# A change to a kernel

A Trainium2 kernel in Tile for eight cores. Each change is traced through the code before it is run; then its result is given, and at the end why.

## The inputs

From the reference program:

~~~python
kernel_name = 'mk_seq_preln_d2_jaxref_r8_9f8cfd'
~~~

The reference program's inputs, by name, type and shape, before any split over the cores:

~~~text
L0_attn_x: bfloat16 [4, 512, 256]
L0_attn_q_kernel: bfloat16 [16, 256, 128]
L0_attn_kv_kernel: bfloat16 [2, 8, 256, 128]
L0_attn_out_kernel: bfloat16 [16, 128, 256]
L0_attn_q_norm_scale: bfloat16 [128]
L0_attn_k_norm_scale: bfloat16 [128]
L0_ffn_gate_w: bfloat16 [16, 256]
L0_ffn_w1: bfloat16 [16, 352, 256]
L0_ffn_w2: bfloat16 [16, 256, 176]
L0_ffn_shared_w1: bfloat16 [704, 256]
L0_ffn_shared_w2: bfloat16 [256, 352]
L1_attn_Wq: bfloat16 [256, 256]
L1_attn_Wk: bfloat16 [256, 256]
L1_attn_Wv: bfloat16 [256, 256]
L1_attn_Wo: bfloat16 [256, 256]
L1_attn_bo: bfloat16 [256]
L1_ffn_w1: bfloat16 [1024, 256]
L1_ffn_b1: bfloat16 [1024]
L1_ffn_w2: bfloat16 [256, 1024]
L1_ffn_b2: bfloat16 [256]
~~~

## The kernel

This version passes the check below. Parts that the changes do not touch are left out, as marked.

~~~python
import math
import ml_dtypes
import numpy as np
from concourse import bass, mybir
from concourse.libnrt import get_dma_mask_from_physical, logical_to_physical_core_id
BF, F16, F32, I32 = mybir.dt.bfloat16, mybir.dt.float16, mybir.dt.float32, mybir.dt.int32
ACT = mybir.ActivationFunctionType
ALU = mybir.AluOpType
AX = mybir.AxisListType
POOL = mybir.EngineType.Pool
ALL = [list(range(8))]
CORES = ("core_a", "core_b", "hbm")
ATTN_SCALE = 0.08838834764831845
SET_EXP, SET_LN_EXP, SET_GELU, SET_SILU = 0, 6, 10, 18
SUM_LO, SUM_HI = 1e-30, 1e30
def input_shard_spec():
    return {
        "L0_attn_x": (("core_a", "core_b"), None, None),
        "L0_attn_q_kernel": ("hbm", None, None),
        "L0_attn_kv_kernel": (None, "hbm", None, None),
        "L0_attn_out_kernel": ("hbm", None, None),
        "L0_ffn_w1": (CORES, None, None),
        "L0_ffn_w2": (CORES, None, None),
        "L1_ffn_w1": (CORES, None),
        "L1_ffn_w2": (None, CORES),
    }
def _const_tables():
    bf = ml_dtypes.bfloat16
    ident = np.eye(128, dtype=np.float32)
    blk = np.kron(np.eye(2), np.full((64, 64), 1.0 / 128.0)).astype(np.float32)
    p = np.arange(128)[:, None]
    c = np.arange(128)[None, :]
    masks = np.concatenate([(p <= c), (p > c)], axis=1).astype(np.float32)
    negm = np.where(masks > 0, 0.0, -1e30).astype(np.float32)
    frac = np.arange(0, 128, 2, dtype=np.float32) / 128
    ts = np.float32(10000.0) ** frac
    ang = (np.arange(512, dtype=np.float32)[None, :] / ts[:, None]).astype(np.float32)
    cos = np.concatenate([np.cos(ang)] * 2, axis=0)
    sin = np.concatenate([np.sin(ang)] * 2, axis=0)
# ... lines 40 to 42 left out
    for r in range(8):
        f = np.arange(352)
        flat[r].reshape(-1)[:352] = 2 * r + f // 176
    sel = np.zeros((17, 6, 128), np.float32)
    for k, row in enumerate(flat.reshape(24, 128)[:6]):
        sel[row, k, np.arange(128)] = 1.0
    return big, big16, sel.reshape(17, 6 * 128).astype(bf)
def _peer(arm, rank):
    phys = logical_to_physical_core_id(arm.logical - arm.logical % 8 + rank)
    return dict(
        pid=phys % 8,
        routing_id=arm.pa.rid,
        dma_engine_mask=get_dma_mask_from_physical(arm.pa.phys, phys),
    )
def kernel(tc, ins, outs):
    nc = tc.nc
    ins = {k: v[:] for k, v in ins.items()}
    V, S, G, P, SY = nc.vector, nc.scalar, nc.gpsimd, nc.tensor, nc.sync
    pid = nc.sync.partition_id()
    half = pid % 2
    big_np, big16_np, sel_np = _const_tables()
    big_d = nc.inline_tensor(big_np, name="ktab")
    big16_d = nc.inline_tensor(big16_np, name="ktab16")
    sel_d = nc.inline_tensor(sel_np, name="ksel")
    import contextlib
    with contextlib.ExitStack() as st:
        cp = st.enter_context(tc.sbuf_pool(name="consts", bufs=1))
        def T(shape, dt, name):
            return cp.tile(shape, dt, name=name)
        sp = st.enter_context(tc.sbuf_pool(name="small", bufs=4))
        p0cm = tc.sbuf_pool(name="l0", bufs=1)
        l0p = p0cm.__enter__()
        def T0(shape, dt, name):
            return l0p.tile(shape, dt, name=name)
        def act_table(set_id):
            ld = mybir.InstLoadActFuncSet(name=nc.get_next_instruction_name(), act_func_set_id=set_id, ins=[], outs=[])
            return tc.keep_in_program_order(S.add_instruction(ld))
        xin = T0([128, 4, 256], BF, "xin")
        xd = ins["L0_attn_x"].rearrange("b t d -> (b t) d")
        xdt = xd.rearrange("(t p) d -> p t d", p=128)
        kvd = ins["L0_attn_kv_kernel"]
        wk = T0([128, 4, 2, 128], BF, "wk")
        wq = T0([128, 8, 2, 128], BF, "wq")
        wv = T0([128, 4, 2, 128], BF, "wv")
        gq = T0([64, 2, 2], BF, "gq")
        big16 = T([128, 128 + 1024], F16, "big16")
        ident16, cosT, sinT = big16[:, 0:128], big16[:, 128:640], big16[:, 640:1152]
        big = T([128, 1024], BF, "big")
        ident, blk, masks = big[:, 0:128], big[:, 128:256], big[:, 256:512]
        negm2 = big[:, 512:1024].rearrange("p (a b) -> p a b", a=2)
        S.dma_start(out=big16[:, 0:128], in_=big16_d[:, 0:128])
        act_table(SET_LN_EXP)
        for i, nm in ((1, "L0_attn_k_norm_scale"), (0, "L0_attn_q_norm_scale")):
            S.dma_start(out=gq[:, i, :], in_=ins[nm].rearrange("(s p) -> p s", s=2))
        SY.dma_start(out=xin[:, 0:2], in_=xdt[:, 0:2])
        SY.dma_start(out=xin[:, 2:4], in_=xdt[:, 2:4])
        SY.dma_start(out=wk[:], in_=kvd[0].rearrange("n (p k) h -> p n k h", k=2))
        SY.dma_start(out=wq[:], in_=ins["L0_attn_q_kernel"].rearrange("n (p k) h -> p n k h", k=2))
        SY.dma_start(out=big16[:, 128:1152], in_=big16_d[:, 128:1152])
        SY.dma_start(out=wv[:], in_=kvd[1].rearrange("n (p k) h -> p n k h", k=2))
        SY.dma_start(out=big[:, 0:512], in_=big_d[:, 0:512])
        nat1 = T0([128, 2, 3, 256], BF, "nat1")
        for j, p0, p1, e, i0 in ((0, 0, 128, 0, 0), (1, 0, 48, 0, 128), (1, 48, 128, 1, 0), (2, 0, 96, 1, 80)):
            SY.dma_start(
                out=nat1[p0:p1, :, j, :],
                in_=ins["L0_ffn_w1"][e].rearrange("(g i) h -> i g h", g=2)[i0 : i0 + p1 - p0],
            )
        sw1 = ins["L0_ffn_shared_w1"].rearrange("(g i) h -> i g h", g=2)
        SY.dma_start(out=nat1[96:128, :, 2, :], in_=sw1[bass.ds(pid * 32, 32)])
        nat2 = T0([128, 2, 384], BF, "nat2")
        for e in range(2):
            SY.dma_start(
                out=nat2[:, :, e * 176 : (e + 1) * 176],
                in_=ins["L0_ffn_w2"][e].rearrange("(k p) i -> p k i", p=128),
            )
        sw2 = ins["L0_ffn_shared_w2"].rearrange("(k p) i -> p k i", p=128)
        SY.dma_start(out=nat2[:, :, 352:384], in_=sw2[:, :, bass.ds(pid * 32, 32)])
        f1n = T0([128, 256], BF, "f1n")
        SY.dma_start(out=f1n[:], in_=ins["L1_ffn_w1"])
        f2n = T0([128, 2, 128], BF, "f2n")
        SY.dma_start(out=f2n[:], in_=ins["L1_ffn_w2"].rearrange("(k p) f -> p k f", p=128))
        natc = T0([128, 2, 256], BF, "natc")
        SY.dma_start(out=natc[0:96], in_=sw1[256:352])
        natc2 = T0([128, 2, 96], BF, "natc2")
        SY.dma_start(out=natc2[:], in_=sw2[:, :, 256:352])
        gwn = T0([16, 256], BF, "gwn")
        SY.dma_start(out=gwn[:], in_=ins["L0_ffn_gate_w"])
        wo = T0([128, 8, 256], BF, "wo")
        SY.dma_start(out=wo[:], in_=ins["L0_attn_out_kernel"].rearrange("n h d -> h n d"))
        xown = T([128, 2, 256], BF, "xown")
        SY.dma_start(out=xown[:], in_=xd[bass.ds(half * 256, 256)].rearrange("(t p) d -> p t d", p=128))
        l1w = T([128, 3, 2, 256], BF, "l1w")
        for i, nm in enumerate(("L1_attn_Wq", "L1_attn_Wk", "L1_attn_Wv")):
            SY.dma_start(out=l1w[:, i], in_=ins[nm].rearrange("(p k) c -> p k c", k=2))
        SY.dma_start(out=big[:, 512:1024], in_=big_d[:, 512:1024])
        sel = T([17, 6 * 128], BF, "sel")
        b1n = T([128, 8], BF, "b1n")
        b1f = T([128, 8], F32, "b1f")
        ones1 = T([128, 256], BF, "ones1")
        G.memset(ones1[:], 1.0)
        onesf = T([128, 128], F32, "onesf")
        G.memset(onesf[:], 1.0)
        epst = T([128, 4], F32, "epst")
        G.memset(epst[:, 0:1], 1e-5)
        G.memset(epst[:, 1:2], 1e-6)
        G.memset(epst[:, 2:3], math.log(ATTN_SCALE))
        gqf = T0([128, 2, 3], F32, "gqf")
        tabs = T0([128, 2, 4, 512], F16, "tabs")
        wpad = T([128, 2, 2, 16, 32], BF, "wpad")
        G.memset(wpad[:], 0.0)
        SY.dma_start(out=sel[0:17, :], in_=sel_d[:, :])
        SY.dma_start(out=b1n[:], in_=ins["L1_ffn_b1"].rearrange("(r p) -> p r", p=128))
        bob2 = T([128, 2, 256], BF, "bob2")
        SY.dma_start(out=bob2[:, 0, :], in_=ins["L1_attn_bo"].unsqueeze(0).to_broadcast([128, 256]))
        SY.dma_start(out=bob2[:, 1, :], in_=ins["L1_ffn_b2"].unsqueeze(0).to_broadcast([128, 256]))
        va = T([128, 4, 4, 129], F16, "va")
        G.memset(va[:, :, :, 128:129], 1.0)
        every = T([128, 8, 2822], BF, "every")
        slot = T0([128, 2822], BF, "slot")
        wc = T([128, 2, 2, 96], BF, "wc")
        w2c = T([128, 256], BF, "w2c")
        gT = T([128, 2, 16], BF, "gT")
        xnT = T0([128, 2, 512], F16, "xnT")
        qT = T0([128, 4, 2, 512], F16, "qT")
        kT = T0([128, 2, 2, 512], F16, "kT")
        rk = T0([128, 16], F32, "rk")
        send = T([128, 2, 256], F16, "send")
        PT = T0([128, 4, 4, 2, 256], BF, "PT")
        enc = T0([128, 4, 8, 128], F16, "enc")
        rca = T([128, 32], F32, "rca")
        prec = T([128, 2, 256], F16, "prec")
        thr = T([128, 2, 2], F32, "thr")
        x1 = T([128, 2, 256], F32, "x1")
        x2 = T([128, 2, 256], F32, "x2")
        xlT = T([128, 2, 256], F16, "xlT")
        xpT = T([128, 2, 256], F16, "xpT")
        with tc.psum_pool(name="ps0", bufs=1, reuse_waits="tile") as ps0, tc.sbuf_pool(name="w0", bufs=2, reuse_waits="tile") as wp:
            def pt(shape, dt, tag, bufs=1):
                return ps0.tile(shape, dt, name=tag, tag=tag, bufs=bufs)
            xn = T0([128, 4, 256], F16, "xn")
            mv = T0([128, 4, 2], F32, "mv0")
            rs = T0([128, 4], F32, "rs0")
            wkr = T0([128, 2, 2, 2, 2, 64], BF, "wkr")
            wqr = T0([128, 4, 2, 2, 2, 64], BF, "wqr")
            partA = T0([128, 4, 256], F16, "partA")
            fa = T0([128, 2], F32, "fa")
            tl = {}
            def first(key, shape, dt, bufs):
                if key not in tl:
                    tl[key] = wp.tile(shape, dt, name=key[0], bufs=bufs)
                return tl[key]
            def TB(e, i, c):
                col = (0, 1, 0, 2)[c]
                src = sinT if c >= 2 else cosT
                sc_ = gqf[:, i, (0, 1, 0, 2)[c] : (0, 1, 0, 2)[c] + 1]
                if e is S:
                    S.activation(tabs[:, i, c, :], src, ACT.Copy, scale=sc_)
                else:
                    e.tensor_scalar(tabs[:, i, c, :], src, sc_, None, op0=ALU.mult)
            def AR(e, n):
                for s in range(2):
                    if n < 2:
                        V.tensor_copy(wkr[:, n, s], wk[:, 2 * n : 2 * n + 2, :, 64 * s : 64 * s + 64].rearrange("p i k c -> p k i c"))
                    else:
                        n0 = 4 * ((n - 2) // 2) + n % 2
                        V.tensor_copy(wqr[:, n - 2, s], wq[:, n0 : n0 + 3 : 2, :, 64 * s : 64 * s + 64].rearrange("p i k c -> p k i c"))
            def PJ(e, n, s):
                w = wkr[:, n] if n < 2 else wqr[:, n - 2]
                tl["pj", n, s] = pt([128, 512], F32, *(("sc", 2), ("a", 4))[s])
                for k in range(2):
                    P.matmul(tl["pj", n, s][:], lhsT=w[:, s, k].rearrange("p i c -> p (i c)"), rhs=xnT[:, k, :], start=k == 0, stop=k == 1)
            def CP(e, n, s):
                S.copy(first(("qs", n), [128, 2, 512], F16, 4)[:, s, :], tl["pj", n, s][:])
            def SQ(e, n, s):
                qs, sq = tl["qs", n][:, s, :], first(("sq", n), [128, 2, 512], BF, 5)[:, s, :]
                if e is S:
                    S.activation(sq, qs, ACT.Square)
                else:
                    e.tensor_tensor(sq, qs, qs, op=ALU.mult)
            def rot(n):
                return (1, kT[:, n]) if n < 2 else (0, qT[:, n - 2])
            def RU(e, n):
                gi, dst = rot(n)
                V.tensor_tensor(dst, tl["qs", n][:], tabs[:, gi, 0:2, :], op=ALU.mult)
            def RW(e, n):
                gi, dst = rot(n)
                for s in range(2):
                    V.tensor_tensor(first(("w", n), [128, 2, 512], F16, 4)[:, 1 - s, :], tl["qs", n][:, s, :], tabs[:, gi, 2 + s, :], op=ALU.mult)
            def RA(e, n):
                gi, dst = rot(n)
                V.tensor_tensor(dst, dst, tl["w", n][:], op=ALU.add)
            def SSK(e, n):
                tl["ssk", n] = pt([128, 8], F32, "a", 4)
                for j in range(4):
                    for s in range(2):
                        P.matmul(tl["ssk", n][:, 2 * j : 2 * j + 2], lhsT=tl["sq", n][:, s, 128 * j : 128 * j + 128], rhs=blk[:, 0::64], start=s == 0, stop=s == 1)
            def RK(e, n):
                r = rk[:, 8 * n : 8 * n + 8]
                S.activation(r, tl["ssk", n][:], ACT.Ln, bias=epst[:, 1:2])
                S.activation(r, r, ACT.Exp, scale=-0.5, bias=epst[:, 2:3])
            def SS(e, n):
                tl["ss", n] = pt([128, 512], F32, "a", 4)
                for s in range(2):
                    P.matmul(tl["ss", n][:], lhsT=blk, rhs=tl["sq", n][:, s, :], start=s == 0, stop=s == 1)
            def LN(e, n):
                S.activation(tl["ss", n][:], tl["ss", n][:], ACT.Ln, bias=epst[:, 1:2])
            def EX(e, n):
                tl["r", n] = wp.tile([128, 512], F16, name="r", bufs=2)
                S.activation(tl["r", n][:], tl["ss", n][:], ACT.Exp, scale=-0.5)
            def QS(e, n):
                dst = qT[:, n - 2]
                V.tensor_tensor(dst, dst, tl["r", n][:].unsqueeze(1).to_broadcast([128, 2, 512]), op=ALU.mult)
            def VP(e, j):
                tl["v", j] = pt([128, 512], F32, "a", 4)
                for k in range(2):
                    P.matmul(tl["v", j][:], lhsT=xnT[:, k, 128 * j : 128 * j + 128], rhs=wv[:, :, k, :], start=k == 0, stop=k == 1)
            def VC(e, j):
                S.copy(va[:, j, :, 0:128], tl["v", j][:].rearrange("p (g h) -> p g h", g=4))
# ... lines 261 to 269 left out
            def WT(e, b):
                tl["wt", b] = pt([128, 8, 128], BF, "a", 4)
                for i, blck in enumerate(blocks[8 * b : 8 * b + 8]):
                    P.transpose(tl["wt", b][:, i, :], blck, ident)
            def WC(e, b):
                n = len(blocks[8 * b : 8 * b + 8])
                S.copy(slot[:, b * 1024 : b * 1024 + n * 128], tl["wt", b][:, 0:n, :].rearrange("p a b -> p (a b)"))
            def LW(e):
                tl["lw"] = tp = pt([128, 8, 128], BF, "a", 4)
                for g in range(2):
                    for k in range(2):
                        P.transpose(tp[:, g * 2 + k, 0:96], natc[0:96, g, k::2], ident[0:96, 0:96])
                for hh in range(2):
                    P.transpose(tp[0:96, 4 + hh, :], natc2[:, hh, :], ident)
                for k in range(2):
                    P.transpose(tp[:, 6 + k, 0:16], gwn[:, k::2], ident[0:16, 0:16])
            def LC(e):
                tp = tl["lw"]
                V.tensor_copy(wc[:].rearrange("p g k c -> p (g k) c"), tp[:, 0:4, 0:96])
                V.tensor_copy(w2c[0:96, :], tp[0:96, 4:6, :].rearrange("p a b -> p (a b)"))
                V.tensor_copy(gT[:], tp[:, 6:8, 0:16])
            def WS(e, c):
                if c == 0:
                    V.tensor_reduce(fa[:, 0:1], f1n[:], axis=AX.X, op=ALU.add, apply_absolute_value=True)
                    V.tensor_reduce(fa[:, 1:2], f2n[:], axis=AX.XY, op=ALU.add, apply_absolute_value=True)
                    return
                for c in range(3):
                    term = slot[:, 2816 + 2 * c : 2818 + 2 * c]
                    e.tensor_copy(term, fa[:])
                    if c < 2:
                        e.tensor_tensor(fa[:], fa[:], term, op=ALU.subtract)
            def BC(e):
                with tc.collective(replica_groups=ALL, shared_outs=[every[:]], sems=1) as cc:
                    (recv,) = cc.sems
                    inc = cc.remote_dma_broadcast_einops(every[:], slot[:], remote_sem=recv, repeat="R p f -> S p R f")
                    cc.wait_inc(recv, inc, acquire=[every[:]])
            def SC(e, kp, j):
                nq = 256 if j < 3 else 128
                tl["sc", kp, j] = sc = pt([128, 2, 2, 256], F32, "sc", 2)
                for h in range(2):
                    for s in range(2):
                        for i in range(2):
                            b = slice(64 * i, 64 * i + 64)
                            P.matmul(sc[:, i, h, 0:nq], lhsT=kT[b, kp, s, 128 * j : 128 * j + 128], rhs=qT[b, 2 * kp + h, s, 128 * j : 128 * j + nq], start=s == 0, stop=s == 1)
            def XP(e, kp, j, i):
                nq = 256 if j < 3 else 128
                S.activation(PT[:, 2 * kp + i, j, :, 0:nq], tl["sc", kp, j][:, i, :, 0:nq], ACT.Exp, scale=rk[:, kp * 8 + j * 2 + i : kp * 8 + j * 2 + i + 1])
            def MK(e, kp, j, i):
                nq = 256 if j < 3 else 128
                pt_ = PT[:, 2 * kp + i, j, :, 0:nq]
                e.tensor_tensor(pt_, pt_, masks[:, 0:nq].unsqueeze(1).to_broadcast([128, 2, nq]), op=ALU.mult)
            def PV(e, kp, t, i):
                g = 2 * kp + i
                js = [j for j in (t - 1, t) if j >= 0]
                tl["o", t, g] = o = pt([128, 2, 129], F32, "a", 4)
                for h in range(2):
                    for j in js:
                        P.matmul(o[:, h, :], lhsT=PT[:, g, j, h, (t - j) * 128 : (t - j) * 128 + 128], rhs=va[:, j, g, :], start=j == js[0], stop=j == js[-1])
            def RC(e, kp, t, i):
                g = 2 * kp + i
                V.reciprocal(rca[:, t * 8 + 2 * g : t * 8 + 2 * g + 2], tl["o", t, g][:, :, 128])
            def EN(e, kp, t, i):
                g = 2 * kp + i
                rc = rca[:, t * 8 + 2 * g : t * 8 + 2 * g + 2]
                V.tensor_tensor(enc[:, t, 2 * g : 2 * g + 2, :], tl["o", t, g][:, :, 0:128], rc.unsqueeze(2).to_broadcast([128, 2, 128]), op=ALU.mult)
            def ET(e, a, t):
                tl["et", a, t] = pt([128, 4, 128], F16, "a", 4)
                for n in range(4):
                    P.transpose(tl["et", a, t][:, n, :], enc[:, t, 4 * a + n, :], ident16)
            def EC(e, a, t):
                (S.copy if e is S else V.tensor_copy)(enc[:, t, 4 * a : 4 * a + 4], tl["et", a, t][:])
            def OP(e, a, t):
                if a == 0:
                    ops = tl["op", t] = pt([128, 256], F32, "a", 4)
                    ops = ops[:]
                else:
                    if t == 0:
                        tl["ops"] = pt([128, 4, 256], F32, "sc", 2)
                    ops = tl["ops"][:, t, :]
                for n in range(4 * a, 4 * a + 4):
                    P.matmul(ops, lhsT=enc[:, t, n, :], rhs=wo[:, n, :], start=n == 4 * a, stop=n == 4 * a + 3)
            def OC(e, t):
                (S.copy if e is S else V.tensor_copy)(partA[:, t, :], tl["op", t][:])
            def X0(e):
                V.tensor_tensor(x1[:], partA[:, bass.ds(vhalf * 2, 2), :], xown[:], op=ALU.add)
            def FL(e, c):
                if c == 0:
                    ok = sp.tile([128, 32], F32, name="ok")
                    V.tensor_scalar(ok[:], rca[:], SUM_HI, None, op0=ALU.is_le)
                    tl["cnt"] = sp.tile([128, 1], F32, name="cnt")
                    V.scalar_tensor_tensor(ok[:], rca[:], SUM_LO, ok[:], op0=ALU.is_ge, op1=ALU.mult)
                    V.tensor_reduce(tl["cnt"][:], ok[:], axis=AX.X, op=ALU.add)
                elif c == 1:
                    tl["fl"] = pt([1, 1], F32, "a", 4)
                    P.matmul(tl["fl"][:], lhsT=tl["cnt"][:], rhs=onesf[:, 0:1], start=True, stop=True)
                else:
                    tl["flag"] = sp.tile([1, 1], I32, name="fl")
                    V.tensor_scalar(tl["flag"][:], tl["fl"][:], 128.0 * 32 - 0.5, None, op0=ALU.is_lt)
            def SD(e):
                V.tensor_tensor(send[:], partA[:, bass.ds((1 - vhalf) * 2, 2), :], tl["ops"][:, bass.ds((1 - vhalf) * 2, 2), :], op=ALU.add)
# ... lines 370 to 397 left out
            with tc.manual_schedule(engines={mybir.EngineType.PE, mybir.EngineType.Activation, mybir.EngineType.DVE}):
                def stats(t):
                    bs = sp.tile([128, 6], F32, name="bs")
                    V.bn_stats(bs[:], xin[:, t, :])
                    return bs
                def rsqrt(t):
                    S.activation(rs[:, t : t + 2], mv[:, t : t + 2, 1], ACT.Ln, bias=epst[:, 0:1])
                    S.activation(rs[:, t : t + 2], rs[:, t : t + 2], ACT.Exp, scale=-0.5)
                def apply(t):
                    V.tensor_scalar(xn[:, t, :], xin[:, t, :], mv[:, t, 0:1], rs[:, t : t + 1], op0=ALU.subtract, op1=ALU.mult)
                def turn(t0):
                    ps = pt([128, 2, 2, 128], F16, "a", 4)
                    for t in range(2):
                        for k in range(2):
                            P.transpose(ps[:, k, t, :], xn[:, t0 + t, k::2], ident16)
                    return ps
                vhalf = V.partition_id() % 2
                warm = pt([128, 2, 512], F32, "sc", 2)
                def keep_warm(n):
                    for i in range(n):
                        P.matmul(warm[:, 0, 0:256], lhsT=ones1[:, 0:128], rhs=ones1[:], start=True, stop=True)
                keep_warm(22)
                b = [stats(0), stats(1)]
                V.bn_aggr(mv[:, 0, :], b[0][:])
# ... lines 422 to 434 left out
                apply(3)
                V.tensor_scalar(gqf[:, :, 2], gqf[:, :, 1], -1.0, None, op0=ALU.mult)
                keep_warm(4)
                tr2 = turn(2)
                V.tensor_copy(xt[:, :, 0:2, :], tr0[:])
                AR(V, first_pair)
                V.tensor_copy(xt[:, :, 2:4, :], tr2[:])
                keep_warm(5)
                engine = dict(S=S, V=V, G=G, P=P)
                for task in order:
# ... lines 445 to 450 left out
            with tc.If(flag != 0):
# ... lines 452 to 457 left out
                with tc.For_i(0, 2, 1) as kp:
                    kk = xn[:].rearrange("p t d -> p (t d)").rearrange("p (s t) -> p s t", s=2)
                    V.tensor_copy(kk.rearrange("p s t -> p (s t)"), kf[:, bass.ds(kp * 1024, 1024)])
                    with tc.For_i(0, 2, 1) as h:
                        qq = xin[:].bitcast(F16).rearrange("p t d -> p (t d)").rearrange("p (s t) -> p s t", s=2)
                        V.tensor_copy(qq.rearrange("p s t -> p (s t)"), qf[:, bass.ds(kp * 2048 + h * 1024, 1024)])
                        for i in range(2):
                            b = slice(64 * i, 64 * i + 64)
                            for t in range(4):
                                js = [j for j in (t - 1, t) if j >= 0]
                                n_ = len(js)
                                sm = wp.tile([128, 2, 128], F32, name="sm", bufs=1)
                                for c, j in enumerate(js):
                                    m0 = (t - j) * 128
                                    sc = pt([128, 128], F32, "a", 4)
                                    for s in range(2):
                                        P.matmul(sc[:], lhsT=kk[b, s, 128 * j : 128 * j + 128], rhs=qq[b, s, 128 * t : 128 * t + 128], start=s == 0, stop=s == 1)
                                    ssb = wp.tile([128, 128], F32, name="ssb", bufs=1)
                                    V.scalar_tensor_tensor(ssb[:], sc[:], rk[:, bass.ds(kp * 8 + (j * 2 + i), 1)], masks[:, m0 : m0 + 128], op0=ALU.mult, op1=ALU.mult)
                                    V.tensor_tensor(ssb[:], ssb[:], negm2[:, 0, m0 : m0 + 128], op=ALU.add)
                                    st_ = pt([128, 128], F32, "a", 4)
                                    P.transpose(st_[:], ssb[:], identf[:])
                                    V.tensor_copy(sm[:, c, :], st_[:])
                                mx = sp.tile([128, 1], F32, name="mx")
                                V.tensor_reduce(mx[:], sm[:, 0:n_, :], axis=AX.XY, op=ALU.max, negate=True)
                                pb = wp.tile([128, 2, 128], BF, name="pb", bufs=1)
                                S.activation(pb[:, 0:n_, :], sm[:, 0:n_, :], ACT.Exp, bias=mx[:])
                                o = pt([128, 129], F32, "a", 4)
                                for c, j in enumerate(js):
                                    st_ = pt([128, 128], BF, "a", 4)
                                    P.transpose(st_[:], pb[:, c, :], ident)
                                    pj = wp.tile([128, 128], BF, name="pj", bufs=1)
                                    V.tensor_copy(pj[:], st_[:])
                                    P.matmul(o[:], lhsT=pj[:], rhs=vf[:, j, bass.ds(kp * 258 + 129 * i, 129)], start=c == 0, stop=c == n_ - 1)
                                rr = sp.tile([128, 1], F32, name="rr")
                                V.reciprocal(rr[:], o[:, 128:129])
                                V.tensor_scalar(ef[:, t, bass.ds(kp * 512 + h * 128 + 256 * i, 128)], o[:, 0:128], rr[:], None, op0=ALU.mult)
                part = wq[:, 0:4].bitcast(F16).rearrange("p n k h -> p n (k h)")
                encs = wk[:].bitcast(F16).rearrange("p n k h -> p (n k) h")
                eff = enc[:].rearrange("p t n h -> p (t n h)")
                pf = part.rearrange("p t d -> p (t d)")
                with tc.For_i(0, 4, 1) as t:
                    et = pt([128, 8, 128], F16, "a", 4)
                    for n in range(8):
                        P.transpose(et[:, n, :], eff[:, bass.ds(t * 1024 + 128 * n, 128)], ident16)
                    V.tensor_copy(encs, et[:])
                    ops = pt([128, 256], F32, "a", 4)
                    for n in range(8):
                        P.matmul(ops[:], lhsT=encs[:, n, :], rhs=wo[:, n, :], start=n == 0, stop=n == 7)
                    V.tensor_copy(pf[:, bass.ds(t * 256, 256)], ops[:])
                po = part.rearrange("p t d -> p (t d)")
                V.tensor_copy(send[:].rearrange("p t d -> p (t d)"), po[:, bass.ds((1 - vhalf) * 512, 512)])
                V.tensor_tensor(x1[:], part[:, bass.ds(vhalf * 2, 2), :], xown[:], op=ALU.add)
                V.memset(ops4[:], 0.0)
            V.tensor_tensor(x1[:], x1[:], ops4[:, bass.ds(vhalf * 2, 2), :], op=ALU.add)
        for i in range(2):
            G.tensor_copy(wpad[:, i, :, :, 0:16], l1w[:, i].rearrange("p k (n c) -> p k n c", c=16))
        def pair_exchange(dst, src_of, stream):
            with tc.collective(replica_groups=ALL, shared_outs=[dst[:]], sems=1, stream=stream) as cc:
                (recv,) = cc.sems
                for arm in tc.SwitchCoreId(n=128, engines=[POOL]):
                    rank = arm.logical % 8
                    to = _peer(arm, rank ^ 1)
                    cc.remote_dma(dst[:], src_of(rank), remote_sem=recv, **to)
                    cc.wait_inc(recv, bin(to["dma_engine_mask"]).count("1"), acquire=[dst[:]])
        G.tensor_copy(b1f[:], b1n[:])
        pair_exchange(prec, lambda rank: send[:], "x0")
        p0cm.__exit__(None, None, None)
        p2 = st.enter_context(tc.sbuf_pool(name="l1", bufs=1, reuse_waits="tile"))
        def T2(shape, dt, name):
            return p2.tile(shape, dt, name=name)
        fq = T2([128, 2, 8, 256], BF, "fq")
        gath = T2([128, 2, 8, 256], BF, "gath")
        fneg = T2([128, 2, 8, 256], BF, "fneg")
        x3 = T2([128, 2, 256], F32, "x3")
        x2b = T2([128, 2, 256], F32, "x2b")
        x3b = T2([128, 2, 256], F32, "x3b")
        v1a = T2([128, 4, 16, 32], F16, "v1a")
        ones16 = T2([128, 32], F16, "ones16")
        wop = T2([128, 4, 256], BF, "wop")
        with tc.psum_pool(name="ps1", bufs=1, reuse_waits="tile") as ps1, tc.sbuf_pool(name="w1", bufs=3, reuse_waits="tile") as wp:
            def pt(shape, dt, tag, bufs=1):
                return ps1.tile(shape, dt, name=tag, tag=tag, bufs=bufs)
            xm = T([128, 2, 256], F16, "xm")
            xmT = T([128, 2, 256], F16, "xmT")
            comb = T([128, 2, 17], BF, "comb")
            G.memset(comb[:, :, 16:17], 1.0)
            combT = T([17, 256], BF, "combT")
            lgs = T([128, 2, 16], F32, "lgs")
            m8 = T([128, 2, 8], F32, "m8")
            ex = T([128, 2, 16], F32, "ex")
            th = T([128, 2, 16], F32, "th")
            sm = T([128, 2], F32, "esum")
            held = {}
            def block(i):
                return 128 if i < 24 else 96
            def gate_up(i):
                r, j = divmod(i, 3)
                n = block(i)
                gu = pt([128, 2, 256], F32, "gu", 4)
                for g in range(2):
                    for k in range(2):
                        if i < 24:
                            c0 = ((j * 2 + g) * 2 + k) * 128
                            w = every[:, r, c0 : c0 + 128]
                        else:
                            w = wc[:, g, k, :]
                        P.matmul(gu[0:n, g, :], lhsT=w, rhs=xmT[:, k, :], start=k == 0, stop=k == 1)
                sg = wp.tile([128, 256], BF, name="sg")
                S.activation(sg[0:n], gu[0:n, 0, :], ACT.Silu)
                return gu, sg
            def hidden(i, gu, sg):
                n = block(i)
                held[i] = wp.tile([128, 256], BF, name="hh", bufs=9)
                V.tensor_tensor(held[i][0:n], gu[0:n, 1, :], sg[0:n], op=ALU.mult)
            def down(i):
                r, j = divmod(i, 3)
                n = block(i)
                if i == 24:
                    return held[i]
                ac = wp.tile([128, 256], BF, name="ac")
                if r < RB:
                    cb = pt([128, 256], F32, "cb")
                    P.matmul(cb[0:n], lhsT=sel[0:17, 128 * i : 128 * i + n], rhs=combT[:], start=True, stop=True)
                    cb = cb[:]
                else:
                    cb = cbs[r][:, j, r - cb_first[r], :]
                V.tensor_tensor(ac[0:n], cb[0:n], held[i][0:n], op=ALU.mult)
                return ac
            RB = 2
            comb_d = nc.dram_tensor("comb_rows", [17, 256], BF)
            cbs, cb_first = {}, {}
            def spread():
                SY.dma_start(out=comb_d[:, :], in_=combT[0:17, :])
                for r0, r1 in ((2, 4), (4, 8)):
                    m = r1 - r0
                    c = wp.tile([128, 3, m, 256], BF, name=f"cbs{r0}", bufs=1)
                    ev = comb_d[2 * r0 : 2 * r1 : 2, :].unsqueeze(0)
                    od_ = comb_d[2 * r0 + 1 : 2 * r1 : 2, :].unsqueeze(0)
                    one = comb_d[16:17, :].unsqueeze(0)
                    for j, a, b, src in ((0, 0, 128, ev), (1, 0, 48, ev), (1, 48, 128, od_), (2, 0, 96, od_), (2, 96, 128, one)):
                        SY.dma_start(out=c[a:b, j], in_=src.to_broadcast([b - a, m, 256]))
                    for r in range(r0, r1):
                        cbs[r], cb_first[r] = c, r0
            def add_out(i, ac):
                r, j = divmod(i, 3)
                n = block(i)
                w2 = every[:, r, 1536 + 256 * j : 1792 + 256 * j] if i < 24 else w2c[0:96, :]
                for t in range(2):
                    P.matmul(y[t][:], lhsT=ac[0:n, 128 * t : 128 * t + 128], rhs=w2, start=i == seq[0], stop=i == seq[-1])
            with tc.manual_schedule(engines={mybir.EngineType.PE, mybir.EngineType.Activation, mybir.EngineType.DVE}):
                warm = pt([128, 256], F32, "gu", 4)
                def keep_warm(n):
                    for i in range(n):
                        P.matmul(warm[:], lhsT=ones1[:, 0:128], rhs=ones1[:], start=True, stop=True)
                keep_warm(20)
                mv = T([128, 2, 2], F32, "mvm")
                rs = T([128, 2], F32, "rsm")
                fsum = sp.tile([128, 2], F32, name="fsum")
                V.tensor_reduce(fsum[:], every[:, :, 2816:2822].rearrange("p r (c i) -> p i r c", i=2), axis=AX.XY, op=ALU.add)
                fs = pt([128, 2], F32, "misc")
                P.matmul(fs[:], lhsT=onesf[:], rhs=fsum[:], start=True, stop=True)
                V.tensor_scalar(thr[:, :, 0], fs[:], 1.0 / 262144.0, 1e-8, op0=ALU.mult, op1=ALU.max)
                V.tensor_scalar(thr[:, :, 1], thr[:, :, 0], -0.5, None, op0=ALU.mult)
                V.tensor_scalar(thr[:, :, 0], thr[:, :, 0], 0.5, None, op0=ALU.mult)
                keep_warm(4)
                for t in range(2):
                    V.tensor_tensor(x1[:, t, :], x1[:, t, :], prec[:, t, :], op=ALU.add)
                bss = []
                for t in range(2):
                    bss.append(sp.tile([128, 6], F32, name="bs"))
                    V.bn_stats(bss[t][:], x1[:, t, :])
                for t in range(2):
                    V.bn_aggr(mv[:, t, :], bss[t][:])
                    S.activation(rs[:, t : t + 1], mv[:, t, 1:2], ACT.Ln, bias=epst[:, 0:1])
                    S.activation(rs[:, t : t + 1], rs[:, t : t + 1], ACT.Exp, scale=-0.5)
                act_table(SET_SILU)
                for t in range(2):
                    V.tensor_scalar(xm[:, t, :], x1[:, t, :], mv[:, t, 0:1], rs[:, t : t + 1], op0=ALU.subtract, op1=ALU.mult)
                y = []
                for t in range(2):
                    xt = pt([128, 2, 128], F16, f"y{t}")
                    for k in range(2):
                        P.transpose(xt[:, k, :], xm[:, t, k::2], ident16)
                    V.tensor_copy(xmT[:, :, 128 * t : 128 * t + 128], xt[:])
                    keep_warm(2)
                lg = pt([128, 2, 16], F32, "misc")
                for t in range(2):
                    for k in range(2):
                        P.matmul(lg[:, t, :], lhsT=xmT[:, k, 128 * t : 128 * t + 128], rhs=gT[:, k, :], start=k == 0, stop=k == 1)
                V.tensor_copy(lgs[:], lg[:])
                for t in range(2):
                    V.max(m8[:, t, :], lgs[:, t, :])
                V.tensor_tensor(th[:], lgs[:], m8[:, :, 0:1].to_broadcast([128, 2, 16]), op=ALU.subtract)
                seq = [24] + list(range(24))
                first = [gate_up(24)]
                S.activation(th[:], th[:], ACT.Tanh, scale=0.5)
                first += [gate_up(0), gate_up(1), gate_up(2)]
                V.tensor_scalar(ex[:], th[:], -1.0, 1.0, op0=ALU.mult, op1=ALU.add)
                V.reciprocal(ex[:], ex[:])
                hidden(24, *first[0])
                V.scalar_tensor_tensor(ex[:], th[:], 1.0, ex[:], op0=ALU.add, op1=ALU.mult)
                V.tensor_tensor(th[:], lgs[:], m8[:, :, 5:6].to_broadcast([128, 2, 16]), op=ALU.is_ge)
                V.tensor_reduce(sm[:], ex[:], axis=AX.X, op=ALU.add)
                hidden(0, *first[1])
                V.reciprocal(sm[:], sm[:])
                V.tensor_tensor(ex[:], ex[:], th[:], op=ALU.mult)
                hidden(1, *first[2])
                V.tensor_tensor(comb[:, :, 0:16], ex[:], sm[:].unsqueeze(2).to_broadcast([128, 2, 16]), op=ALU.mult)
                hidden(2, *first[3])
                hidden(3, *gate_up(3))
                gu4 = gate_up(4)
                ct = pt([17, 2, 128], BF, "misc")
                for t in range(2):
                    P.transpose(ct[:, t, :], comb[:, t, :], ident)
                S.copy(combT[0:17, :], ct[:].rearrange("p t c -> p (t c)"))
                spread()
                hidden(4, *gu4)
                y = [pt([128, 256], F32, f"y{t}") for t in range(2)]
                for c in range(2):
                    G.tensor_scalar(fneg[:, c], every[:, :, 2304 + 256 * c : 2560 + 256 * c], thr[:, c, 1:2], None, op0=ALU.is_lt)
                G.memset(wop[:], 0.0)
                for a in range(4):
                    SY.dma_start(out=wop[32 * a : 32 * a + 16], in_=ins["L1_attn_Wo"].rearrange("(g a c) d -> a c g d", g=4, a=4)[a])
                G.memset(v1a[:], 0.0)
                G.memset(v1a[:, :, :, 16:17], 1.0)
                G.memset(ones16[:], 1.0)
                done = 0
                queue = []
                for q in range(6, 25):
                    gu = gate_up(seq[q])
                    i = seq[done]
                    queue.append((i, down(i)))
                    done += 1
                    hidden(seq[q], *gu)
                    while len(queue) > 1:
                        add_out(*queue.pop(0))
                    if q in (8, 12):
                        c = (q - 8) // 4
                        V.tensor_scalar(fq[:, c], every[:, :, 2304 + 256 * c : 2560 + 256 * c], thr[:, c, 0:1], None, op0=ALU.is_gt)
                        G.tensor_tensor(fq[:, c], fq[:, c], fneg[:, c], op=ALU.subtract)
                while done < 25:
                    i = seq[done]
                    queue.append((i, down(i)))
                    done += 1
                    add_out(*queue.pop(0))
                while queue:
                    add_out(*queue.pop(0))
                act_table(SET_LN_EXP)
        with tc.psum_pool(name="ps2", bufs=1, reuse_waits="tile") as ps2, tc.sbuf_pool(name="w2", bufs=3, reuse_waits="tile") as wp:
            def pt(shape, dt, tag, bufs=1):
                return ps2.tile(shape, dt, name=tag, tag=tag, bufs=bufs)
            def keep_warm(n, tile):
                for i in range(n):
                    P.matmul(tile, lhsT=ones1[:, 0:128], rhs=ones1[:], start=True, stop=True)
            xl = T2([128, 2, 256], F16, "xl")
            xf = T2([128, 2, 256], F16, "xf")
# ... lines 715 to 724 left out
            def stats(src):
                bs = sp.tile([128, 6], F32, name="bs")
                V.bn_stats(bs[:], src)
                return bs
            def aggregate(c, t, bs):
                V.bn_aggr(mv[:, c, t, :], bs[:])
                r = rs[:, c, t : t + 1]
                S.activation(r, mv[:, c, t, 1:2], ACT.Ln, bias=epst[:, 0:1])
                S.activation(r, r, ACT.Exp, scale=-0.5)
            def norm_apply(c, t, src, dst):
                V.tensor_scalar(dst, src, mv[:, c, t, 0:1], rs[:, c, t : t + 1], op0=ALU.subtract, op1=ALU.mult)
            def norm_turn(t, src, dstT, copy):
                xt = pt([128, 2, 128], F16, "ob", 4)
                for k in range(2):
                    P.transpose(xt[:, k, :], src[:, k::2], ident16)
                copy(dstT, xt[:])
            def pj_bank():
                return pt([128, 2, 256], F32, "ob", 4)
            def project(i, h, src, dst, copy, which=(0, 1)):
                ps = pj_bank()
                for a in which:
                    for k in range(2):
                        P.matmul(ps[:, a, :], lhsT=wpad[:, i, k, 8 * h + 4 * a : 8 * h + 4 * a + 4, :], rhs=src[:, k, :], start=k == 0, stop=k == 1)
                a0, a1 = which[0], which[-1] + 1
                copy(dst[:, 2 * h + a0 : 2 * h + a1, :], ps[:, a0:a1])
            def values(s, src, fill=0):
                ps = pj_bank()
                keep_warm(fill, ps[:, 0, :])
                for t in range(2):
                    for k in range(2):
                        P.matmul(ps[:, t, :], lhsT=src[:, k, 128 * t : 128 * t + 128], rhs=l1w[:, 2, k, :], start=k == 0, stop=k == 1)
                V.tensor_copy(v1a[:, 2 * s : 2 * s + 2, :, 0:16], ps[:].rearrange("p t (n c) -> p t n c", c=16))
            pts = {}
            def probs(hp, c, fill=0):
                hg, i0 = divmod(2 * hp, 4)
                sc = pt([128, 2, 2, 256], F32, "sc", 2)
                keep_warm(fill, sc[:, 0, 0, :])
                for jj in range(2):
                    for a in range(2):
                        b0 = 32 * (i0 + a)
                        jt = 2 * c + jj
                        P.matmul(sc[:, a, jj, :], lhsT=k1T[b0 : b0 + 32, hg, 128 * jt : 128 * jt + 128], rhs=q1T[b0 : b0 + 32, hg, :], start=True, stop=True)
                pe = wp.tile([128, 2, 2, 256], BF, name="pe", bufs=11)
                S.activation(pe[:], sc[:], ACT.Exp, scale=0.25)
                pts[hp, c] = pe
            def open_group():
                return [pt([128, 512], F32, "ob", 4) for _ in range(2)]
            def weighted(og, g, hps, jts, which):
                for w in which:
                    for jt in jts:
                        for hp in hps:
                            for a in range(2):
                                n = 2 * hp + a
                                b = 32 * (n % 4)
                                lhsT = ones16[:] if w else v1a[:, jt, n, :]
                                P.matmul(og[w][b : b + 32, 0:256], lhsT=lhsT, rhs=pts[hp, jt // 2][:, a, jt % 2, :], start=jt == 0, stop=jt == 3)
            def normalise(og, g, eng):
                if eng is V:
                    V.reciprocal(rcT[:, g, :], og[1][:, 0:256])
                else:
                    S.activation(rcT[:, g, :], og[1][:, 0:256], ACT.Ln)
                    S.activation(rcT[:, g, :], rcT[:, g, :], ACT.Exp, scale=-1.0)
                V.tensor_tensor(oT[:, g, :], og[0][:, 0:256], rcT[:, g, :], op=ALU.mult)
            def check_range(g):
                G.tensor_scalar(okT[:, g, 0, :], rcT[:, g, :], SUM_LO, None, op0=ALU.is_ge)
                G.tensor_scalar(okT[:, g, 1, :], rcT[:, g, :], SUM_HI, None, op0=ALU.is_le)
            def count(fps, g):
                for c in range(2):
                    P.matmul(fps[0:1, 0, 0:256], lhsT=ones1[:, 0:1], rhs=okT[:, g, c, :], start=g + c == 0, stop=g + c == 4)
            def out_proj(ps, gs):
                for t in range(2):
                    for g in gs:
                        P.matmul(ps[t][:, 0:256], lhsT=oT[:, g, 128 * t : 128 * t + 128], rhs=wop[:, g, :], start=g == 0, stop=g == 3)
            fls = sp.tile([1, 256], F32, name="fls")
            cnt = sp.tile([1, 1], F32, name="cnt")
            fli = sp.tile([1, 1], I32, name="fl")
            def finish(ps, fps=None):
                bs = []
                for t in range(2):
# ... lines 804 to 814 left out
                if fps:
                    V.tensor_scalar(fli[:], cnt[:], 256.0 * 1024 - 0.5, None, op0=ALU.is_lt)
                for t in range(2):
                    norm_turn(t, xf[:, t, :], xfT[:, :, 128 * t : 128 * t + 128], V.tensor_copy)
            def ffn():
                yp = [pt([128, 512], F32, "sc", 2) for _ in range(2)]
                def down(r):
                    for t in range(2):
                        P.matmul(yp[t][:, 0:256], lhsT=hT[:, r, 128 * t : 128 * t + 128], rhs=fq[:, 1, r, :], start=r == 0, stop=r == 7)
                        if r == 7:
                            V.tensor_tensor(outb[:, t, :], x3b[:, t, :], yp[t][:, 0:256], op=ALU.add)
# ... lines 826 to 835 left out
            with tc.manual_schedule(engines=ENG3):
                warm = pt([128, 256], F32, "sc", 2)[:]
                keep_warm(14, warm)
                bs = []
                for t in range(2):
# ... lines 841 to 847 left out
                for t in range(2):
                    norm_turn(t, xl[:, t, :], xlT[:, :, 128 * t : 128 * t + 128], (V.tensor_copy, S.copy)[t])
                    keep_warm(2, warm)
            pair_exchange(xpT, lambda rank: xlT[:], "x1")
            G.memset(gath[:], 0.0)
            for t in range(2):
                G.tensor_tensor(x2b[:, t, :], x2[:, t, :], bob2[:, 0, :], op=ALU.add)
            with tc.manual_schedule(engines=ENG3):
                project(1, 0, xlT, k1T[:, :, 0:256], S.copy, (0,))
                project(0, 0, xlT, q1T, V.tensor_copy, (0,))
                keep_warm(4, warm)
                probs(0, 0)
                probs(1, 0)
# ... lines 861 to 908 left out
                check_range(3)
                keep_warm(6, fps[:, 1, 0:256])
                out_proj(ps, (3,))
                keep_warm(4, fps[:, 1, 0:256])
                count(fps, 3)
                keep_warm(12, fps[:, 1, 0:256])
                finish(ps, fps)
                flag1 = nc.values_load(fli[:], min_val=0, max_val=1)
            with tc.If(flag1 != 0):
# ... lines 918 to 923 left out
                with tc.For_i(0, 4, 1) as hg:
                    qk = wp.tile([128, 768], F16, name="qk", bufs=1)
                    V.tensor_copy(qk[:, 0:256], qf[:, bass.ds(hg * 256, 256)])
                    V.tensor_copy(qk[:, 256:768], kf[:, bass.ds(hg * 512, 512)])
                    for i in range(4):
                        for t in range(2):
                            s = pt([128, 2, 2, 256], F32, "sc", 2)
                            sf = s[:, 0].rearrange("p a b -> p (a b)")
                            P.matmul(sf, lhsT=qk[32 * i : 32 * i + 32, 128 * t : 128 * t + 128], rhs=qk[32 * i : 32 * i + 32, 256:768], start=True, stop=True)
                            mx = sp.tile([128, 1], F32, name="mx")
                            V.tensor_reduce(mx[:], sf, axis=AX.X, op=ALU.max)
                            V.tensor_scalar(mx[:], mx[:], -0.25, None, op0=ALU.mult)
                            pb = wp.tile([128, 512], BF, name="pb1", bufs=1)
                            S.activation(pb[:], sf, ACT.Exp, scale=0.25, bias=mx[:])
# ... lines 938 to 940 left out
                            pj = wp.tile([128, 4, 128], BF, name="pj1", bufs=1)
# ... lines 942 to 945 left out
                            rr = sp.tile([128, 1], F32, name="rr")
                            V.reciprocal(rr[:], o[:, 16:17])
                            V.tensor_scalar(o1[:, t, bass.ds(hg * 128 + 32 * i, 16)], o[:, 0:16], rr[:], None, op0=ALU.mult)
                for t in range(2):
                    tp = pt([128, 4, 128], F16, "ob", 4)
# ... lines 951 to 977 left out
~~~

## The check

Each version is built for the chip and then run in the instruction-level simulator with its race detector on. The run must end, and the outputs must be finite and agree with the reference within bounds. A version can fail by a data race, a semaphore race, a deadlock, NaN or inf, wrong values, a read of memory that it has not written, or a refusal by the build. The simulator fills memory that was never written with NaN and refuses most reads of bytes that still belong to an earlier tile. Tile gives a tile its slot at its first write; tiles of one tag take their slots in the order in which the code first writes them, while other ready work may be reordered; a deadlock over slots is found when the kernel is built.

## Change 1, to the kernel above

~~~diff
--- before.py
+++ after.py
@@ -135,7 +135,7 @@
         for i, nm in enumerate(("L1_attn_Wq", "L1_attn_Wk", "L1_attn_Wv")):
             SY.dma_start(out=l1w[:, i], in_=ins[nm].rearrange("(p k) c -> p k c", k=2))
         SY.dma_start(out=big[:, 512:1024], in_=big_d[:, 512:1024])
-        sel = T([17, 6 * 128], BF, "sel")
+        sel = T([128, 6 * 128], BF, "sel")
         b1n = T([128, 8], BF, "b1n")
         b1f = T([128, 8], F32, "b1f")
         ones1 = T([128, 256], BF, "ones1")
@@ -150,6 +150,7 @@
         tabs = T0([128, 2, 4, 512], F16, "tabs")
         wpad = T([128, 2, 2, 16, 32], BF, "wpad")
         G.memset(wpad[:], 0.0)
+        G.memset(sel[:], 0.0)
         SY.dma_start(out=sel[0:17, :], in_=sel_d[:, :])
         SY.dma_start(out=b1n[:], in_=ins["L1_ffn_b1"].rearrange("(r p) -> p r", p=128))
         bob2 = T([128, 2, 256], BF, "bob2")
@@ -542,7 +543,8 @@
             xmT = T([128, 2, 256], F16, "xmT")
             comb = T([128, 2, 17], BF, "comb")
             G.memset(comb[:, :, 16:17], 1.0)
-            combT = T([17, 256], BF, "combT")
+            combT = T([128, 256], BF, "combT")
+            G.memset(combT[:], 0.0)
             lgs = T([128, 2, 16], F32, "lgs")
             m8 = T([128, 2, 8], F32, "m8")
             ex = T([128, 2, 16], F32, "ex")
@@ -578,7 +580,7 @@
                 ac = wp.tile([128, 256], BF, name="ac")
                 if r < RB:
                     cb = pt([128, 256], F32, "cb")
-                    P.matmul(cb[0:n], lhsT=sel[0:17, 128 * i : 128 * i + n], rhs=combT[:], start=True, stop=True)
+                    P.matmul(cb[0:n], lhsT=sel[:, 128 * i : 128 * i + n], rhs=combT[:], start=True, stop=True)
                     cb = cb[:]
                 else:
                     cb = cbs[r][:, j, r - cb_first[r], :]
@@ -606,31 +608,31 @@
                 for t in range(2):
                     P.matmul(y[t][:], lhsT=ac[0:n, 128 * t : 128 * t + 128], rhs=w2, start=i == seq[0], stop=i == seq[-1])
             with tc.manual_schedule(engines={mybir.EngineType.PE, mybir.EngineType.Activation, mybir.EngineType.DVE}):
-                warm = pt([128, 256], F32, "gu", 4)
+                warm = pt([128, 256], F32, "cb")
                 def keep_warm(n):
                     for i in range(n):
                         P.matmul(warm[:], lhsT=ones1[:, 0:128], rhs=ones1[:], start=True, stop=True)
-                keep_warm(20)
+                keep_warm(16)
                 mv = T([128, 2, 2], F32, "mvm")
                 rs = T([128, 2], F32, "rsm")
                 fsum = sp.tile([128, 2], F32, name="fsum")
                 V.tensor_reduce(fsum[:], every[:, :, 2816:2822].rearrange("p r (c i) -> p i r c", i=2), axis=AX.XY, op=ALU.add)
                 fs = pt([128, 2], F32, "misc")
                 P.matmul(fs[:], lhsT=onesf[:], rhs=fsum[:], start=True, stop=True)
+                keep_warm(14)
+                for t in range(2):
+                    V.tensor_tensor(x1[:, t, :], x1[:, t, :], prec[:, t, :], op=ALU.add)
+                bss = []
+                for t in range(2):
+                    bss.append(sp.tile([128, 6], F32, name="bs"))
+                    V.bn_stats(bss[t][:], x1[:, t, :])
+                for t in range(2):
+                    V.bn_aggr(mv[:, t, :], bss[t][:])
+                    S.activation(rs[:, t : t + 1], mv[:, t, 1:2], ACT.Ln, bias=epst[:, 0:1])
+                    S.activation(rs[:, t : t + 1], rs[:, t : t + 1], ACT.Exp, scale=-0.5)
                 V.tensor_scalar(thr[:, :, 0], fs[:], 1.0 / 262144.0, 1e-8, op0=ALU.mult, op1=ALU.max)
                 V.tensor_scalar(thr[:, :, 1], thr[:, :, 0], -0.5, None, op0=ALU.mult)
                 V.tensor_scalar(thr[:, :, 0], thr[:, :, 0], 0.5, None, op0=ALU.mult)
-                keep_warm(4)
-                for t in range(2):
-                    V.tensor_tensor(x1[:, t, :], x1[:, t, :], prec[:, t, :], op=ALU.add)
-                bss = []
-                for t in range(2):
-                    bss.append(sp.tile([128, 6], F32, name="bs"))
-                    V.bn_stats(bss[t][:], x1[:, t, :])
-                for t in range(2):
-                    V.bn_aggr(mv[:, t, :], bss[t][:])
-                    S.activation(rs[:, t : t + 1], mv[:, t, 1:2], ACT.Ln, bias=epst[:, 0:1])
-                    S.activation(rs[:, t : t + 1], rs[:, t : t + 1], ACT.Exp, scale=-0.5)
                 act_table(SET_SILU)
                 for t in range(2):
                     V.tensor_scalar(xm[:, t, :], x1[:, t, :], mv[:, t, 0:1], rs[:, t : t + 1], op0=ALU.subtract, op1=ALU.mult)
~~~

### Trace

1. The hunks, in diff order.
 - `sel` goes from 17 to 128 partitions, same 768 bf16 columns, pool `consts`.
 - `G.memset(sel[:], 0.0)` is added before the DMA into `sel[0:17, :]`.
 - `combT` goes from [17, 256] to [128, 256] bf16, with a `G.memset(combT[:], 0.0)`.
 - In `down`, the stationary operand becomes `sel[:, ...]`; the moving operand `combT[:]` is now 128 partitions.
 - `warm` in `ps1` moves from tag "gu" (4 slots) to "cb" (1 slot).
 - `keep_warm(20)` becomes 16, and the later `keep_warm(4)` becomes 14.
 - The three `thr` instructions move behind the x1/prec adds, the statistics and the `rs` activations.

2. Space. `sel` costs 768 x 2 = 1536 B per partition and `combT` 256 x 2 = 512 B, whatever the partition count, since an SBUF tile reserves its bytes on all 128 partitions. Growth is zero, and this closes.

3. Who writes `sel` before its first read? The memset covers 128 x 768. The DMA `SY.dma_start(out=sel[0:17, :], in_=sel_d[:, :])` then covers rows 0 to 16. `sel_d` comes from `sel.reshape(17, 6 * 128)`, so the shapes agree. Could the memset land after the DMA and wipe the table? Both name the tile `sel`, the memset is traced first, and the write-after-write dependency puts a semaphore wait on the sync queue between them. Rows 17 to 127 hold zero and rows 0 to 16 the table. Closed by the order of the two lines.

4. Who writes `combT`? The memset fills 128 x 256. Later `S.copy(combT[0:17, :], ct[:]...)` overwrites rows 0 to 16, behind the memset by the same kind of dependency. `spread` reads only `combT[0:17, :]`. The memset is on Pool, which is not in the manual schedule, and is traced after the Pool work of `pair_exchange(prec, ...)`. Could Activation's wait for it close a cycle? The memset has no input, and what the x0 exchange waits for, `send` and the other cores of `replica_groups=ALL` among it, comes from work traced before this block. The PE, ACT and DVE streams already wait for `prec` through the x1 add, long before the copy. No cycle forms.

5. The matmul. For i = 0, `lhsT=sel[:, 0:128]` is [128, 128] and `rhs=combT[:]` is [128, 256], giving [128, 256]. For i = 3 the columns are 384 to 511. For i = 5, the last with r < RB = 2, they are 640 to 767, the end of the tile. i = 24 returns earlier. K is 128 on both operands, starting at partition 0, and the output is 256 fp32 = 1 KiB in one bank. The added 111 rows contribute 0 x 0 = 0, so the sums stay the same. The two memsets cover both tails.

6. PSUM in `ps1`: gu 4, cb 1, misc 1, y0 1, y1 1 come to 8 banks, the whole memory. `warm` is [128, 256] fp32, the shape of `cb`, so neither the tag's size nor the count changes.

7. Does `warm` on the single "cb" slot block the first real `cb`? The users of `warm` are `keep_warm(16)`, `keep_warm(14)` and `keep_warm(2)` twice in the transpose loop. All are traced before `lg`. The first real `cb` comes in the loop over q: q = 6 calls `down(24)`, which returns `held[24]`; q = 7 calls `down(0)`, which takes the slot. PE is in program order, so the last `warm` matmul is already issued and the tile's release needs nothing later. `warm` is never read. For i = 1 the slot waits on the DVE multiply of `ac` for i = 0, which depends on nothing after it. No deadlock arises here.

8. The "gu" tag loses its `warm` tile. `gate_up(24)`, 0, 1, 2 take four slots; `gate_up(3)` needs the slot of 24, released by `hidden(24, ...)`, which DVE runs before it needs anything from block 3. The hidden calls for 0, 1 and 2 are also traced before their slots are reused. This closes without the old tile.

9. First use of a bank that `ps0` held. The new first write in `ps1` is to "cb" rather than "gu". Its bank may have held `ops4`, whose last reader is the DVE add into `x1` after the If. That add is traced before the new pool, and `reuse_waits="tile"` makes the reuse wait for the old tile. The add depends on no `ps1` work, so PE waits for a bounded time.

10. The moved `thr` instructions. `fs` sits in "misc" (1 slot), and the next misc tile is `lg`. DVE now holds `fs` through two adds, two `bn_stats` and two `bn_aggr`. Is there a circle: `lg` waits for `fs`, DVE waits for PE? The DVE work before `thr` needs `prec` and `x1`, not PE. After `thr` it does `xm`, PE then transposes, and only then comes `lg`. The order is straight.

11. Values of `thr`. The three lines keep their order: column 0 scaled and clamped, column 1 from column 0 by -0.5, column 0 halved. The readers, `fneg` on Pool and `fq` on DVE at q = 8 and 12, are traced much later. `x1`, `mv` and `rs` do not touch `thr` or `fs`. The `fs` read and the longer run of 14 filler matmuls share time, which raises a collision question: the Trainium skill's PSUM page states that two engines on one bank and quadrant at once raise an error. `fs` is in the misc bank and `warm` in the cb bank, and two live tiles do not share a bank.

12. Activation tables. `Ln` and `Exp` for `rs` are still issued before `act_table(SET_SILU)`, and the `thr` block uses DVE only. The small tiles `bs` and `fsum` keep their tags and counts in `sp`. No semaphore is added or removed by hand.

13. Weighing. No step leaves a fault. The riskiest new access is the 128-row read of `sel` and `combT`, closed by the two Pool memsets that cover every byte and are traced before the DMA and the copy that fill rows 0 to 16. `_const_tables`, `ffn` and `finish` are partly left out, but the changed lines meet them only through `sel`'s printed return shape. The forecast is a pass.

Verdict before the run: it passes the check (chance of passing: 95 in 100).

### Result

The version passed the check.

## Why change 1 passed

A near version deadlocked:

~~~text
concourse.bass_interp.DeadlockException: Deadlock detected!
Tile y1_1532 (needed by I-1533, InstMatmult from kernel.py::643) is waiting for a slot of tag 'y1' (without tag= or offset=, a tile's tag is its name) of pool 'ps1' (bufs=1); all of that tag's slots are held by y1_1471.
If the tiles on a line above must be live at the same time, raise bufs= for their tag or give some of them another tag.
Core 0, ins I-1534, InstMatmult from kernel.py::643 deadlocked waiting for instruction I-1533, InstMatmult from kernel.py::643 to start in instruction I-1534
[cut]
~~~

From that version to this one:

~~~diff
--- before.py
+++ after.py
@@ -609,5 +609,5 @@
                     P.matmul(y[t][:], lhsT=ac[0:n, 128 * t : 128 * t + 128], rhs=w2, start=i == seq[0], stop=i == seq[-1])
             with tc.manual_schedule(engines={mybir.EngineType.PE, mybir.EngineType.Activation, mybir.EngineType.DVE}):
-                warm = pt([128, 256], F32, "y1")
+                warm = pt([128, 256], F32, "cb")
                 def keep_warm(n):
                     for i in range(n):
~~~

The risk is the filler tile `warm`: it is written by `keep_warm(16)` and written again by every later `keep_warm`, the last being `keep_warm(2)` in the t = 1 trip, after that trip's transposes. Its slot comes free only after that last write, so with a one-slot tag no other tile of that tag may be first written on PE in between.

With `warm = pt([128, 256], F32, "cb")` this holds. "cb" has one slot, and its next tile comes from `down(0)` at q = 7 (at q = 6, `down(24)` returns `held[i]`), long after the last filler matmul.

The near version used "y1", also one slot. There `xt = pt([128, 2, 128], F16, f"y{t}")` at t = 1 asks for the slot while `keep_warm(2)` of the same trip is still to come. PE runs in program order, so the transpose waits for a release that stands behind it. The message says this: `y1_1532` is waiting for the slot held by `y1_1471`. Counted from the hunk header, line 643 is the `P.transpose` into `xt`, and `warm` is the only "y1" tile before it. The rule comes from the code's order and from the message.

The widened matmul is sound because `G.memset(sel[:], 0.0)` and `G.memset(combT[:], 0.0)` cover the added 111 rows.

The trace in hindsight. The forecast was right. Step 7 decided it: it listed every use of `warm`, put the last before `lg`, and put the first real "cb" tile at q = 7. The near version's deadlock bears out that this order is what matters.

Step 9 rested on a guess: "may have held" is not shown.

The pass settles, for the simulator, the doubts over the "gu" slots in step 8, the later read of `fs` in steps 10 and 11, and the zeroed rows in steps 3 to 5. Nothing was run on a chip.

To carry over. When a filler tile is moved to another PSUM tag, find its last write on PE and check that no other tile of that tag needs the slot before it when the tag has too few slots.
